# A change to a kernel

A Trainium2 kernel in raw Bass. Each change is traced through the code before it is run; then its result is given, and at the end why.

## The inputs

From the reference program:

~~~python
kernel_name = 'mk_conv_preact_d2_conv_nchw64_r2_a839ab'
~~~

The reference program's inputs, by name, type and shape:

~~~text
x: float32 [32, 32, 56, 56]
L0_conv_weight: float32 [32, 3136, 288]
L0_conv_bias: float32 [32, 3136]
L1_conv_W_emb: float32 [32, 32]
L1_conv_b_emb: float32 [32]
L1_conv_W_att: float32 [64, 1]
L1_conv_b_att: float32 [1]
L1_conv_W_conv: float32 [64, 32]
L1_conv_b_conv: float32 [32]
L1_conv_gamma: float32 [32]
L1_conv_beta: float32 [32]
~~~

## The kernel

This version passes the check below. Parts that the changes do not touch are left out, as marked.

~~~python
from contextlib import ExitStack
import concourse.bass as bass
from concourse import mybir
FP32 = mybir.dt.float32
U32 = mybir.dt.uint32
ALU = mybir.AluOpType
ACT = mybir.ActivationFunctionType
AX = mybir.AxisListType
BATCH, C, H, W = 32, 32, 56, 56
N = H * W
K = 3
IN_DIM = C * K * K
NEIGHBOURS = 16
P = 128
PER = P // C
GROUPS = BATCH // PER
HP, WP = H + 2, W + 2
EPS = 1e-5
CH = 448
NCH = N // CH
QN = N // PER
QH = H // PER
ROWLEN = C + 2
TCOLS = 112
TSTEP = N // TCOLS
def gate(engine, sem, value, passed):
    engine.wait_ge(sem, value)
    engine.sem_inc(passed, 1)
# ... lines 29 to 31 left out
        enter = stack.enter_context
# ... lines 33 to 43 left out
        cleared = enter(nc.semaphore("n0_cleared"))
        chain = enter(nc.semaphore("n0_chain"))
# ... lines 46 to 112 left out
def convolve(nc, weight, xg, conv):
# ... lines 114 to 116 left out
    with ExitStack() as stack:
        enter = stack.enter_context
# ... lines 119 to 122 left out
        ident = enter(nc.sbuf_tensor("ident_c", [P, P], FP32))
        w_ps = enter(nc.psum_tensor("w_ps", [P, 2, 512], FP32))
        conv_ps = enter(nc.psum_tensor("conv_ps", [P, 2, SLOTS, P], FP32))
# ... lines 126 to 130 left out
        turned = enter(nc.semaphore("c_turned"))
# ... lines 132 to 135 left out
        passed = enter(nc.semaphore("c_passed"))
# ... lines 137 to 151 left out
            def body(row, before, j, r, u):
                if u is None:
                    sp.wait_ge(multiplied, row * W + W)
                    for k in range(K):
                        sp.dma_start(windows[k:KC:K, r, :, :],
                                     xg_rows[:, bass.ds(row + k, PER, QH), :]).then_inc(win_loaded[r], 16)
                    return
                sp.wait_ge(turned, before + SLOTS)
                for q in range(PER):
                    at = (row * W + j * (2 * SLOTS) + (u * SLOTS + q * QN)) * IN_DIM
                    sp.dma_start(w_in[C * q:C * (q + 1), u, :, :].rearrange("o s i -> o (s i)"),
                                 weight_rows[:, bass.ds(at, SLOTS * IN_DIM)]).then_inc(w_loaded[u], 16)
# ... lines 164 to 180 left out
            def turn(before, s, u):
                pe.wait_ge(wt_ready, before + (s + 1))
                for k in range(K):
                    last = nc.tensor.transpose(w_ps[0:KC, s % 2, k * P:(k + 1) * P], w_in[:, u, s, k::K], ident[:])
                last.then_inc(turned, 1)
            def body(row, before, j, r, u):
                if u is None:
                    gate(pe, win_loaded[r], (row - r) * (8 * K) + 16 * K, passed)
                    return
                pe.wait_ge(w_loaded[u], (row * CHUNKS + j) * (16 * PER) + 16 * PER)
                turn(before, 0, u)
                pe.wait_ge(copied, (row * CHUNKS + j) * 2 + (u + 1))
                for s in range(SLOTS):
                    if s + 1 < SLOTS:
                        turn(before, s + 1, u)
                    pe.wait_ge(wt_ready, before + (s + 1 + WT_FREE))
                    for k in range(K):
                        x_k = windows[:, r, :, :].rearrange("p q (b w) -> p q b w", w=WP)[:, :, :, bass.ds(j * (2 * SLOTS) + (u * SLOTS + s + k), 1)]
                        last = nc.tensor.matmul(conv_ps[:, u, s, :], w_turned[:, s, k * P:(k + 1) * P], x_k,
                                                start=k == 0, stop=k == K - 1)
                    last.then_inc(multiplied, 1)
# ... lines 202 to 205 left out
            def body(row, before, j, r, u):
                if u is None:
                    return
                for s in range(SLOTS):
                    act.wait_ge(turned, before + (s + 1 + TURN_FREE))
                    act.wait_ge(multiplied, before + (s - SLOTS + 1 + MUL_FREE))
                    nc.scalar.activation(w_turned[:, s, :], w_ps[0:KC, s % 2, 0:K * P], ACT.Copy).then_inc(wt_ready, 1)
# ... lines 213 to 216 left out
            def body(row, before, j, r, u):
                if u is None:
                    return
                dve.wait_ge(multiplied, before + (SLOTS + MUL_FREE))
                for q in range(PER):
                    rows = slice(C * q, C * (q + 1))
                    last = nc.vector.tensor_copy(
                        conv_sb[rows, :, bass.ds(row * W + (j * (2 * SLOTS) + u * SLOTS), SLOTS)],
                        conv_ps[rows, u, :, C * q:C * q + BATCH].rearrange("p s b -> p b s"))
                last.then_inc(copied, 1)
            each_half(dve, body)
def prepare(nc, x, conv, bias, W_emb, W_att, feat, unit, base, half_sq, table):
    conv_rows, base_rows = conv.rearrange("b c n -> (b c) n"), base.rearrange("b c n -> (b c) n")
    x_rows = x.rearrange("b c h w -> (b c) (h w)")
    TBANK = 3
    TBANKS = -(-TSTEP // TBANK)
    TRING = 4
    TW = PER * ROWLEN
    STORES = 2 + 3 * PER
    with ExitStack() as stack:
        enter = stack.enter_context
# ... lines 238 to 253 left out
        table_ps = enter(nc.psum_tensor("table_ps", [P, TRING, 512], FP32))
        const_loaded = enter(nc.semaphore("p_const"))
        cleared = enter(nc.semaphore("p_cleared"))
        shares_made = enter(nc.semaphore("p_shares"))
        const_ready = enter(nc.semaphore("p_ready"))
        chain = enter(nc.semaphore("p_chain"))
        chain_act = enter(nc.semaphore("p_chain_act"))
# ... lines 261 to 359 left out
        def _(act):
            act.wait_ge(const_ready, 1)
            with act.Fori(0, GROUPS // 2) as i:
                for par in range(2):
# ... lines 364 to 369 left out
                    act.wait_ge(half_made, g * NCH + 1)
                    act.wait_ge(feat_ready, g + 1)
                    nc.scalar.activation(squares[:, :], feat_sb[:, par, :], ACT.Square,
                                         accum_out=col(par, sumsq)).then_inc(chain_act, 1)
# ... lines 374 to 376 left out
                    nc.scalar.activation(unit_sb[:, par, :], feat_sb[:, par, :], ACT.Copy,
# ... lines 378 to 384 left out
                    for c0, n in ((0, 4), (4, 3)):
                        act.wait_ge(half_made, g * NCH + (c0 + n + 1))
                        nc.scalar.activation(half_sb[:, c0 * CH:(c0 + n) * CH].rearrange("p (a b) -> p a b", b=CH),
                                             half_ps[0:PER, 0:n, 0:CH], ACT.Copy).then_inc(half_ready, 1)
                    act.sem_clear(chain_act)
        @block.tensor
        def _(pe):
            pe.wait_ge(const_loaded, 16 * (2 * PER + 2))
            nc.tensor.matmul(half_ps[:, 0, 0:2], w_emb_t[:].rearrange("k b c -> k (b c)"), w_att[:], start=True, stop=True).then_inc(shares_made, 1)
            pe.sem_inc(half_made, 1)
            pe.wait_ge(const_ready, 1)
            with pe.Fori(0, GROUPS // 2) as i:
                for par in range(2):
                    g = i * 2 + par
                    pe.wait_ge(feat_ready, g + 1)
                    for t in range(TBANKS):
# ... lines 401 to 404 left out
                        for k in range(t * TBANK, min((t + 1) * TBANK, TSTEP)):
                            at = (k - t * TBANK) * TW
                            last = nc.tensor.matmul(table_ps[0:TCOLS, t % TRING, at:at + TW],
                                                    feat_sb[:, par, k::TSTEP], to_table[:].rearrange("p b c -> p (b c)"),
                                                    start=True, stop=True)
                        last.then_inc(table_made, 1)
                    pe.wait_ge(squares_ready, g + 1)
                    for c in range(NCH):
                        pe.wait_ge(half_ready, g * 2 + (1 if c < 4 else 2))
                        nc.tensor.matmul(half_ps[0:PER, c % 4, 0:CH], halves[:], squares[:, c * CH:(c + 1) * CH],
                                         start=True, stop=True).then_inc(half_made, 1)
        @block.gpsimd
        def _(pool):
            pool.sem_inc(half_ready, 1)
            pool.sem_inc(table_ready, 1)
            pool.wait_ge(cleared, 1)
            nc.gpsimd.affine_select(out=to_table[:, :, 0:C], in_=to_table[:, :, 0:C], compare_op=ALU.not_equal, fill=1.0,
                                    base=0, pattern=[[-C, PER], [-1, C]], channel_multiplier=1).then_inc(cleared, 1)
            with pool.Fori(0, GROUPS // 2) as i:
                for par in range(2):
                    g = i * 2 + par
                    pool.wait_ge(stored[par], (i + 1) * (16 * STORES))
                    pool.dma_start(x1_sb[:, par, :], conv_rows[bass.ds(g * P, P), :]).then_inc(loaded[par], 16)
                    pool.dma_start(x_sb[:, par, :], x_rows[bass.ds(g * P, P), :]).then_inc(loaded[par], 16)
                    pool.wait_ge(feat_ready, g + 1)
                    nc.gpsimd.tensor_tensor(x_sb[:, par, :], x1_sb[:, par, :], feat_sb[:, par, :], ALU.add).then_inc(base_ready, 1)
TILES = PER * N // P
# ... lines 432 to 456 stand in the diff
    NB = len(BANKS)
    LAST = NB * BANK
    KD = C + 2
    F0 = 64
# ... lines 461 to 479 stand in the diff
        total = enter(nc.sbuf_tensor("total", [P, 2], FP32))
        inverse = enter(nc.sbuf_tensor("inverse", [P, 1], FP32))
        attn = enter(nc.sbuf_tensor("attn", [P, NEIGHBOURS], FP32))
        weighted = enter(nc.sbuf_tensor("weighted", [P, NEIGHBOURS, C], FP32))
        summed = enter(nc.sbuf_tensor("summed", [P, 2, C], FP32))
        y_sb = enter(nc.sbuf_tensor("y_sb", [C, 2, N], FP32))
        ident = enter(nc.sbuf_tensor("ident_a", [P, P], FP32))
# ... lines 487 to 490 left out
        att_bias = enter(nc.sbuf_tensor("att_bias", [P, 1], FP32))
        to_y = enter(nc.sbuf_tensor("to_y", [F0 + C, C], FP32))
        ps = enter(nc.psum_tensor("psum", [P, 8 * BANK], FP32))
        cleared = enter(nc.semaphore("a_cleared"))
# ... lines 495 to 498 left out
        ident_ready = enter(nc.semaphore("a_ident"))
        half0_loaded = enter(nc.semaphore("a_half0"))
        half1_loaded = enter(nc.semaphore("a_half1"))
        scored = enter(nc.semaphore("a_scored"))
        scores_in = enter(nc.semaphore("a_scores_in"))
# ... lines 504 to 509 stand in the diff
        pe_passed = enter(nc.semaphore("a_pe_passed"))
        dve_passed = enter(nc.semaphore("a_dve_passed"))
        near0a = enter(nc.semaphore("a_near0a"))
        near0b = enter(nc.semaphore("a_near0b"))
        near1a = enter(nc.semaphore("a_near1a"))
        near1b = enter(nc.semaphore("a_near1b"))
        logits_ready = enter(nc.semaphore("a_logits"))
        exp_ready = enter(nc.semaphore("a_exp"))
        summed_ready = enter(nc.semaphore("a_summed"))
        sums_turned = enter(nc.semaphore("a_turned"))
        sums_in = enter(nc.semaphore("a_sums_in"))
        y_made = enter(nc.semaphore("a_y_made"))
        y_in = enter(nc.semaphore("a_y_in"))
        y_stored0 = enter(nc.semaphore("a_y_stored0"))
        y_stored1 = enter(nc.semaphore("a_y_stored1"))
        chain = enter(nc.semaphore("a_chain"))
# ... lines 526 to 537 stand in the diff
                sp.dma_start(att_own[C:C + 1, :], b_att.rearrange("(k o) -> k o", o=1)).then_inc(const_loaded, 16)
                sp.dma_start(att_other[0:C, :], W_att[C:2 * C, :]).then_inc(const_loaded, 16)
                sp.dma_start(to_y[0:C, :], W_conv[0:C, :]).then_inc(const_loaded, 16)
                sp.dma_start(to_y[C:C + 1, :], b_conv.rearrange("(o k) -> o k", o=1)).then_inc(const_loaded, 16)
                sp.dma_start(to_y[F0:F0 + C, :], W_conv[C:2 * C, :]).then_inc(const_loaded, 16)
            def load_half(g, half):
                sp.wait_ge(y_made, g * YG + (half + 1) * (YG // 2))
                cols = slice(half * 2 * N, (half + 1) * 2 * N)
                at = bass.ds(g * COLS + half * 2 * N, 2 * N)
# ... lines 547 to 583 stand in the diff
        def _(pe):
            pe.sem_inc(y_made, YG)
            pe.sem_inc(scored, STAGE_FREE)
            pe.wait_ge(const_loaded, 16 * 7)
            pe.wait_ge(spread_ready, 1)
            nc.tensor.matmul(ps[:, 0:1], spread[:], att_own[:], start=True, stop=False)
# ... lines 590 to 628 stand in the diff
            act.sem_inc(sums_in, SUMS_FREE)
            act.sem_inc(y_in, Y_FREE)
            for par in range(2):
# ... lines 632 to 668 stand in the diff
        def _(dve):
            dve.sem_inc(scores_free, SCORES_FREE)
            dve.sem_inc(near_free, NEAR_FREE)
            dve.sem_inc(sums_turned, SUMMED_FREE)
# ... lines 673 to 678 stand in the diff
            dve.wait_ge(const_loaded, 16 * 7)
# ... lines 680 to 763 stand in the diff
    out_rows = out.rearrange("b c h w -> (b c) (h w)")
    with ExitStack() as stack:
        enter = stack.enter_context
        y_all = enter(nc.sbuf_tensor("y_all", [P, GROUPS, N], FP32))
        base_sb = enter(nc.sbuf_tensor("base_sb", [P, 4, N], FP32))
        stats = enter(nc.sbuf_tensor("stats_o", [P, GROUPS * NCH, 6], FP32))
# ... lines 770 to 774 left out
        cleared = enter(nc.semaphore("o_cleared"))
        const_loaded = enter(nc.semaphore("o_const"))
        average_ready = enter(nc.semaphore("o_average"))
        chain = enter(nc.semaphore("o_chain"))
# ... lines 779 to 783 left out
        y_loaded = [enter(nc.semaphore(f"o_y{g}")) for g in range(GROUPS)]
        base_loaded = [enter(nc.semaphore(f"o_b{g}")) for g in range(GROUPS)]
        stored = [enter(nc.semaphore(f"o_s{g}")) for g in range(GROUPS)]
# ... lines 787 to 791 left out
        def _(sp):
            for b in range(PER):
                for i, src in enumerate((gamma, beta)):
                    sp.dma_start(affine[C * b:C * (b + 1), i:i + 1], src.rearrange("(c o) -> c o", o=1)).then_inc(const_loaded, 16)
            for g in range(GROUPS):
                sp.dma_start(y_all[:, g, :], y_rows[g * P:(g + 1) * P, :]).then_inc(y_loaded[g], 16)
            for g in range(GROUPS):
# ... lines 799 to 802 left out
        def _(pool):
            nc.gpsimd.memset(average[:], 0.0).then_inc(average_ready, 1)
            for n, d in enumerate(range(1 - PER, PER)):
                pool.wait_ge(average_ready, n + 1)
                nc.gpsimd.affine_select(out=average[:], in_=average[:], compare_op=ALU.not_equal, fill=1.0 / PER,
                                        base=C * d, pattern=[[-1, P]], channel_multiplier=1).then_inc(average_ready, 1)
            for g in range(GROUPS):
                pool.wait_ge(added, g + 1)
                pool.dma_start(out_rows[g * P:(g + 1) * P, :], y_all[:, g, :]).then_inc(stored[g], 16)
            for g in range(GROUPS):
                pool.wait_ge(stored[g], 16)
        @block.vector
        def _(dve):
            steps = [0]
            def link(instruction):
                steps[0] += 1
                instruction.then_inc(chain, 1)
                dve.wait_ge(chain, steps[0])
            link(nc.vector.memset(col(eps), EPS))
            for g in range(GROUPS):
                dve.wait_ge(y_loaded[g], 16)
                for c in range(NCH):
                    nc.vector.bn_stats(stats[:, g * NCH + c, :], y_all[:, g, c * CH:(c + 1) * CH]).then_inc(chain, 1)
                    steps[0] += 1
            dve.wait_ge(chain, steps[0])
            link(nc.vector.bn_aggr(moments[:], stats[:].rearrange("p a b -> p (a b)")))
            dve.sem_inc(cleared, 1)
            dve.wait_ge(averaged, 1)
            link(nc.vector.tensor_copy(col(mean), average_ps[:, 0:1]))
            link(nc.vector.tensor_tensor(col(dev), moments[:, 0:1], col(mean), ALU.subtract))
            link(nc.vector.tensor_tensor(col(second), col(dev), col(dev), ALU.mult))
            link(nc.vector.tensor_tensor(col(second), col(second), moments[:, 1:2], ALU.add))
# ... lines 835 to 863 left out
def build(nc, x, weight, bias, W_emb, b_emb, W_att, b_att, W_conv, b_conv, gamma, beta, out):
    xg = nc.dram_tensor("xg", [C, HP, BATCH, WP], FP32).ap()
    conv, base, y = (nc.dram_tensor(name, [BATCH, C, N], FP32).ap() for name in ("conv", "base", "y"))
    feat, unit = (nc.dram_tensor(name, [C, BATCH * N], FP32).ap() for name in ("feat", "unit"))
    half_sq = nc.dram_tensor("half_sq", [BATCH * N], FP32).ap()
    table = nc.dram_tensor("table", [BATCH * N, ROWLEN], FP32).ap()
# ... lines 870 to 894 left out
~~~

## The check

Each version is built for the chip and then run in the instruction-level simulator with its race detector on. The run must end, and the outputs must be finite and agree with the reference within bounds. A version can fail by a data race, a semaphore race, a deadlock, NaN or inf, wrong values, a read of memory that it has not written, or a refusal by the build. The simulator fills memory that was never written with NaN and refuses most reads of bytes that still belong to an earlier tile.

## Change 1, to the kernel above

~~~diff
--- before.py
+++ after.py
@@ -432,25 +432,39 @@
 HALF_TILES = TILES // 2
 TAIL = N % P
 FULL = N // P
-TURN_LAG = 3
-ATT_LAG = 2
+ROW_LAG = 1
+ATT_LAG = 3
+EXP_LAG = 4
+TURN_LAG = 4
 PEEL = 4
-def each_tile(engine, body, between=None):
-    for half in range(2):
-        first = half * HALF_TILES
-        b = 2 * half
-        for k in range(first, first + PEEL):
-            body(k, k % 2, k // 2, b)
-        if between is not None:
-            between(half)
+def each_tile(engine, body, between):
+    def start(g, half):
+        for k in range(half * HALF_TILES, half * HALF_TILES + PEEL):
+            body(g, k, k % 2, k // 2, 2 * half)
+        between(g, half)
+    def others(g, half):
+        first, b = half * HALF_TILES, 2 * half
         for k0, count, batch in ((first + PEEL, FULL - PEEL, b), (first + FULL, 1, None), (first + FULL + 1, FULL, b + 1)):
             if batch is None:
-                body(k0, k0 % 2, k0 // 2, (b, b + 1))
+                body(g, k0, k0 % 2, k0 // 2, (b, b + 1))
                 continue
             with engine.Fori(0, count // 2) as i:
                 for u in range(2):
                     k = k0 + u
-                    body(i * 2 + k, k % 2, i + k // 2, batch)
+                    body(g, i * 2 + k, k % 2, i + k // 2, batch)
+    def rest(g):
+        others(g, 0)
+        start(g, 1)
+        others(g, 1)
+    start(0, 0)
+    with engine.Fori(0, GROUPS - 1) as g:
+        rest(g)
+        start(g + 1, 0)
+    rest(GROUPS - 1)
+def begun(g, k, lag):
+    return not (isinstance(g, int) and isinstance(k, int) and g * TILES + k < lag)
+def earlier(k, lag):
+    return k - lag + TILES if isinstance(k, int) and k < lag else k - lag
 def attend(nc, feat, unit, half_sq, table, W_emb, b_emb, W_att, b_att, W_conv, b_conv, y):
     BANK = 512
     BANKS = [(c, min(BANK, N - c)) for c in range(0, N, BANK)]
@@ -461,19 +475,34 @@
     LOADS = 4
     COLS = PER * N
     H8 = NEIGHBOURS // 2
+    PART = 224
+    PARTS = N // PART
+    PASSED = NEIGHBOURS
+    FLAG = LAST + BANK - 1
     NEVER = -3.0e38
+    ALL = GROUPS * TILES
+    OWN_LAG = 2
     with ExitStack() as stack:
         enter = stack.enter_context
         queries = enter(nc.sbuf_tensor("queries", [KD, 2, P], FP32))
         points = enter(nc.sbuf_tensor("points", [KD, COLS], FP32))
         hidden = enter(nc.sbuf_tensor("hidden", [F0 + C, COLS], FP32))
         scores = enter(nc.sbuf_tensor("scores", [P, 2, N], FP32))
-        best = enter(nc.sbuf_tensor("best", [P, 2, NEIGHBOURS], FP32))
-        place = enter(nc.sbuf_tensor("place", [P, 2, NEIGHBOURS], U32))
+        found = enter(nc.sbuf_tensor("found", [P, PARTS, H8], FP32))
+        rest = enter(nc.sbuf_tensor("rest", [P, PARTS * H8], FP32))
+        best = enter(nc.sbuf_tensor("best", [P, NEIGHBOURS + 1], FP32))
+        doubt = enter(nc.sbuf_tensor("doubt", [P, 2], FP32))
+        ones = enter(nc.sbuf_tensor("ones", [P, 1], FP32))
+        doubts = enter(nc.sbuf_tensor("doubts", [1, 1], U32))
+        place = enter(nc.sbuf_tensor("place", [P, NEIGHBOURS], U32))
+        placed = enter(nc.sbuf_tensor("placed", [P, NEIGHBOURS], FP32))
+        swap = enter(nc.sbuf_tensor("swap", [P, NEIGHBOURS], FP32))
+        own_place = enter(nc.sbuf_tensor("own_place", [P, TILES], FP32))
+        own_number = enter(nc.sbuf_tensor("own_number", [P, TILES], U32))
         row = enter(nc.sbuf_tensor("row", [P, 2, NEIGHBOURS], U32))
-        first_row = enter(nc.sbuf_tensor("first_row", [P, 6], FP32))
+        batch_row = enter(nc.sbuf_tensor("batch_row", [P, TILES], FP32))
         near = enter(nc.sbuf_tensor("near", [P, 2, NEIGHBOURS, ROWLEN], FP32))
-        share = enter(nc.sbuf_tensor("share", [P, TILES], FP32))
+        own = enter(nc.sbuf_tensor("own", [P, TILES, ROWLEN], FP32))
         logit = enter(nc.sbuf_tensor("logit", [P, 2, 2, NEIGHBOURS], FP32))
         top = enter(nc.sbuf_tensor("top", [P, 1], FP32))
         expd = enter(nc.sbuf_tensor("expd", [P, 2, NEIGHBOURS], FP32))
@@ -504,6 +533,11 @@
         staged0 = enter(nc.semaphore("a_staged0"))
         staged1 = enter(nc.semaphore("a_staged1"))
         scores_free = enter(nc.semaphore("a_scores_free"))
+        doubt_ready = enter(nc.semaphore("a_doubt"))
+        doubts_made = enter(nc.semaphore("a_doubts_made"))
+        doubts_in = enter(nc.semaphore("a_doubts_in"))
+        own_in = enter(nc.semaphore("a_own_in"))
+        numbered = enter(nc.semaphore("a_numbered"))
         rows_ready = enter(nc.semaphore("a_rows_ready"))
         near_free = enter(nc.semaphore("a_near_free"))
         pool_passed = enter(nc.semaphore("a_pool_passed"))
@@ -526,12 +560,12 @@
         block = enter(nc.Block())
         half_loaded, near_in, y_stored = [half0_loaded, half1_loaded], [(near0a, near0b), (near1a, near1b)], [y_stored0, y_stored1]
         staged = [staged0, staged1]
-        STAGE_FREE, SCORES_FREE, BANKS_FREE, NEAR_FREE, SUMMED_FREE, SUMS_FREE, Y_FREE = 2 * NB, 2, NB, 2, 2, 1, 1
+        STAGE_FREE, SCORES_FREE, BANKS_FREE, NEAR_FREE, SUMMED_FREE, SUMS_FREE, Y_FREE = 2 * NB, 2, NB, 2, 2, 4, 1
         YG = PER * NCH
         half_sq_row = half_sq.rearrange("(o n) -> o n", o=1)
         @block.sync
         def _(sp):
-            sp.wait_ge(cleared, 8)
+            sp.wait_ge(cleared, 9)
             with nc.allow_non_contiguous_dma(reason="a few small weights"):
                 sp.dma_start(emb_bias[0:C, :], b_emb.rearrange("(k o) -> k o", o=1)).then_inc(const_loaded, 16)
                 sp.dma_start(att_own[0:C, :], W_att[0:C, :]).then_inc(const_loaded, 16)
@@ -547,37 +581,33 @@
                 sp.dma_start(points[0:C, cols], unit[:, at]).then_inc(half_loaded[half], 16)
                 sp.dma_start(hidden[0:C, cols], feat[:, at]).then_inc(half_loaded[half], 16)
                 sp.dma_start(points[C:C + 1, cols], half_sq_row[:, at]).then_inc(half_loaded[half], 16)
-                with nc.allow_non_contiguous_dma(reason="one number of each table row"):
-                    sp.dma_start(share[:, half * HALF_TILES:(half + 1) * HALF_TILES],
-                                 table[at, C + 1].rearrange("(k p) -> p k", p=P)).then_inc(half_loaded[half], 16)
-            def group(g, last):
-                def body(k, par, pair, batch):
-                    tile = g * TILES + k
-                    sp.wait_ge(scored, tile * NB + (STAGE_FREE - NB))
-                    sp.dma_start(queries[0:C, par, :], unit[:, bass.ds(tile * P, P)]).then_inc(staged[par], 16)
-                    sp.dma_start(queries[C + 1:C + 2, par, :], half_sq_row[:, bass.ds(tile * P, P)]).then_inc(staged[par], 16)
-                def between(half):
-                    if half == 0:
-                        load_half(g, 1)
-                    elif not last:
-                        load_half(g + 1, 0)
-                each_tile(sp, body, between)
+                with nc.allow_non_contiguous_dma(reason="a table row for each partition"):
+                    sp.dma_start(own[:, half * HALF_TILES:(half + 1) * HALF_TILES, :],
+                                 table[at, :].rearrange("(k p) c -> p k c", p=P)).then_inc(half_loaded[half], 16)
+            def body(g, k, par, pair, batch):
+                tile = g * TILES + k
+                sp.wait_ge(scored, tile * NB + (STAGE_FREE - NB))
+                sp.dma_start(queries[0:C, par, :], unit[:, bass.ds(tile * P, P)]).then_inc(staged[par], 16)
+                sp.dma_start(queries[C + 1:C + 2, par, :], half_sq_row[:, bass.ds(tile * P, P)]).then_inc(staged[par], 16)
+            def between(g, half):
+                if half == 0:
+                    load_half(g, 1)
+                elif not isinstance(g, int):
+                    load_half(g + 1, 0)
             load_half(0, 0)
-            with sp.Fori(0, GROUPS - 1) as g:
-                group(g, False)
-            group(GROUPS - 1, True)
+            each_tile(sp, body, between)
         @block.gpsimd
         def _(pool):
-            pool.wait_ge(cleared, 8)
+            nc.gpsimd.iota(own_number[:], [[P, TILES]], base=0, channel_multiplier=1).then_inc(numbered, 1)
+            pool.wait_ge(cleared, 9)
             nc.gpsimd.affine_select(out=ident[:], in_=ident[:], compare_op=ALU.not_equal, fill=1.0, base=0,
                                     pattern=[[-1, P]], channel_multiplier=1).then_inc(ident_ready, 1)
             with pool.Fori(0, GROUPS * TILES // 2) as i:
                 for par in range(2):
                     tile = i * 2 + par
                     pool.wait_ge(near_free, tile + 1)
-                    for j in range(NEIGHBOURS):
-                        if j % H8 == 0:
-                            gate(pool, rows_ready, tile * 2 + (j // H8 + 1), pool_passed)
+                    gate(pool, rows_ready, tile + 1, pool_passed)
+                    for j in range(1, NEIGHBOURS):
                         pool.indirect_dma_start(near[:, par, j, :], None, table[:, :],
                                                 bass.IndirectOffsetOnAxis(ap=row[:, par, j:j + 1], axis=0)).then_inc(near_in[par][j // H8], 16)
         @block.tensor
@@ -590,39 +620,51 @@
             nc.tensor.matmul(ps[:, 0:1], spread[:], att_other[:], start=False, stop=True).then_inc(bias_made, 1)
             pe.wait_ge(const_ready, 1)
             pe.wait_ge(ident_ready, 1)
-            with pe.Fori(0, GROUPS) as g:
-                def turn(k, par):
-                    tile = g * TILES + k
-                    pe.wait_ge(summed_ready, tile + 1)
-                    pe.wait_ge(sums_in, tile + SUMS_FREE)
-                    nc.tensor.transpose(ps[0:C, LAST:LAST + P], summed[:, par, :], ident[:]).then_inc(sums_turned, 1)
-                def convolve_1x1(half):
-                    turned = TILES if half else HALF_TILES + PEEL - TURN_LAG
-                    pe.wait_ge(sums_in, g * TILES + (turned + SUMS_FREE))
-                    for c in range(2 * NCH):
-                        at = half * 2 * N + c * CH
-                        pe.wait_ge(y_in, g * YG + (half * (YG // 2) + c + Y_FREE))
-                        nc.tensor.matmul(ps[0:C, LAST:LAST + CH], to_y[:], hidden[:, at:at + CH],
-                                         start=True, stop=True).then_inc(y_made, 1)
-                    gate(pe, y_in, g * YG + ((half + 1) * (YG // 2) + Y_FREE), pe_passed)
-                def body(k, par, pair, batch):
-                    tile = g * TILES + k
-                    if isinstance(k, int) and k in (0, HALF_TILES):
-                        pe.wait_ge(half_loaded[k // HALF_TILES], g * (16 * LOADS) + 16 * LOADS)
-                    pe.wait_ge(staged[par], (g * (TILES // 2) + pair) * 32 + 32)
-                    parts = [(0, P, batch)] if isinstance(batch, int) else [(0, TAIL, batch[0]), (TAIL, P - TAIL, batch[1])]
-                    for c, (at, width) in enumerate(BANKS):
-                        gate(pe, scores_in, tile * NB + (c + 1), pe_passed)
-                        for r0, rows, b in parts:
-                            last = nc.tensor.matmul(ps[r0:r0 + rows, at:at + width], queries[:, par, r0:r0 + rows],
-                                                    points[:, b * N + at:b * N + at + width], start=True, stop=True)
-                        last.then_inc(scored, 1)
-                    if not isinstance(k, int) or k >= TURN_LAG:
-                        turn(k - TURN_LAG, (par + TURN_LAG) % 2)
-                each_tile(pe, body, lambda half: convolve_1x1(0) if half else None)
-                for k in range(TILES - TURN_LAG, TILES):
-                    turn(k, k % 2)
-                convolve_1x1(1)
+            def add_doubts(tile):
+                gate(pe, doubt_ready, tile + 1, pe_passed)
+                gate(pe, sums_in, tile + (SUMS_FREE - TURN_LAG + 1), pe_passed)
+                for i in range(2):
+                    last = nc.tensor.matmul(ps[0:1, FLAG:FLAG + 1], ones[:], doubt[:, i:i + 1], start=i == 0, stop=i == 1)
+                last.then_inc(doubts_made, 1)
+                gate(pe, doubts_in, tile + 1, pe_passed)
+            def turn(tile, par):
+                pe.wait_ge(summed_ready, tile + 1)
+                pe.wait_ge(sums_in, tile + SUMS_FREE)
+                nc.tensor.transpose(ps[0:C, LAST:LAST + P], summed[:, par, :], ident[:]).then_inc(sums_turned, 1)
+            def convolve_1x1(g, half):
+                pe.wait_ge(sums_in, g * TILES + ((half + 1) * HALF_TILES + SUMS_FREE))
+                for c in range(2 * NCH):
+                    at = half * 2 * N + c * CH
+                    pe.wait_ge(y_in, g * YG + (half * (YG // 2) + c + Y_FREE))
+                    nc.tensor.matmul(ps[0:C, LAST:LAST + CH], to_y[:], hidden[:, at:at + CH],
+                                     start=True, stop=True).then_inc(y_made, 1)
+                gate(pe, y_in, g * YG + ((half + 1) * (YG // 2) + Y_FREE), pe_passed)
+            def body(g, k, par, pair, batch):
+                tile = g * TILES + k
+                if isinstance(k, int) and k in (0, HALF_TILES):
+                    gate(pe, half_loaded[k // HALF_TILES], g * (16 * LOADS) + 16 * LOADS, pe_passed)
+                pe.wait_ge(staged[par], (g * (TILES // 2) + pair) * 32 + 32)
+                parts = [(0, P, batch)] if isinstance(batch, int) else [(0, TAIL, batch[0]), (TAIL, P - TAIL, batch[1])]
+                for c, (at, width) in enumerate(BANKS):
+                    gate(pe, scores_in, tile * NB + (c + 1), pe_passed)
+                    for r0, rows, b in parts:
+                        last = nc.tensor.matmul(ps[r0:r0 + rows, at:at + width], queries[:, par, r0:r0 + rows],
+                                                points[:, b * N + at:b * N + at + width], start=True, stop=True)
+                    last.then_inc(scored, 1)
+                if begun(g, k, 1):
+                    add_doubts(tile - 1)
+                if begun(g, k, TURN_LAG):
+                    turn(tile - TURN_LAG, (par + TURN_LAG) % 2)
+            def between(g, half):
+                if half:
+                    convolve_1x1(g, 0)
+                elif not isinstance(g, int):
+                    convolve_1x1(g - 1, 1)
+            each_tile(pe, body, between)
+            add_doubts(ALL - 1)
+            for tile in range(ALL - TURN_LAG, ALL):
+                turn(tile, tile % 2)
+            convolve_1x1(GROUPS - 1, 1)
         @block.scalar
         def _(act):
             act.sem_inc(scores_in, BANKS_FREE)
@@ -632,37 +674,58 @@
                 act.sem_inc(y_stored[par], 16)
             act.wait_ge(bias_made, 1)
             nc.scalar.activation(att_bias[:], ps[:, 0:1], ACT.Copy).then_inc(const_ready, 1)
-            with act.Fori(0, GROUPS) as g:
-                def finish(k, par):
-                    tile = g * TILES + k
-                    act.wait_ge(logits_ready, tile + 1)
-                    nc.scalar.activation(expd[:, par, :], logit[:, par, 1, :], ACT.Exp,
-                                         accum_out=total[:, par:par + 1]).then_inc(exp_ready, 1)
-                    act.wait_ge(sums_turned, tile + (1 + SUMMED_FREE))
-                    nc.scalar.activation(hidden[F0:F0 + C, bass.ds(k * P, P)], ps[0:C, LAST:LAST + P],
-                                         ACT.Copy).then_inc(sums_in, 1)
-                def store_y(half):
-                    for b in range(2):
-                        act.wait_ge(y_stored[b], g * 32 + (half + 1) * 16)
-                        for c in range(NCH):
-                            made = half * (YG // 2) + b * NCH + c + 1
-                            act.wait_ge(y_made, g * YG + (made + YG))
-                            nc.scalar.activation(y_sb[:, b, c * CH:(c + 1) * CH], ps[0:C, LAST:LAST + CH], ACT.Copy).then_inc(y_in, 1)
-                        act.wait_ge(y_in, g * YG + (made + Y_FREE))
-                        act.dma_start(y[bass.ds(g * PER + (2 * half + b), 1), :, :].rearrange("o c n -> (o c) n"),
-                                      y_sb[:, b, :]).then_inc(y_stored[b], 16)
-                def body(k, par, pair, batch):
-                    tile = g * TILES + k
-                    act.wait_ge(scores_free, tile + (SCORES_FREE - 1))
-                    for c, (at, width) in enumerate(BANKS):
-                        act.wait_ge(scored, tile * NB + (c + 1 + STAGE_FREE))
-                        nc.scalar.activation(scores[:, par, at:at + width], ps[:, at:at + width], ACT.Copy).then_inc(scores_in, 1)
-                    if not isinstance(k, int) or k >= TURN_LAG:
-                        finish(k - TURN_LAG, (par + TURN_LAG) % 2)
-                each_tile(act, body, lambda half: store_y(0) if half else None)
-                for k in range(TILES - TURN_LAG, TILES):
-                    finish(k, k % 2)
-                store_y(1)
+            def copy_doubts(tile):
+                act.wait_ge(doubts_made, tile + 1)
+                nc.scalar.activation(doubts[:], ps[0:1, FLAG:FLAG + 1], ACT.Copy).then_inc(doubts_in, 1)
+            def copy_own(tile, k, par):
+                act.wait_ge(near_free, tile + 1)
+                nc.scalar.activation(near[:, par, 0:1, :], own[:, bass.ds(k, 1), :], ACT.Copy).then_inc(own_in, 1)
+            def exponentiate(tile, par):
+                act.wait_ge(logits_ready, tile + 1)
+                nc.scalar.activation(expd[:, par, :], logit[:, par, 1, :], ACT.Exp,
+                                     accum_out=total[:, par:par + 1]).then_inc(exp_ready, 1)
+            def finish(tile, k):
+                act.wait_ge(sums_turned, tile + (1 + SUMMED_FREE))
+                nc.scalar.activation(hidden[F0:F0 + C, bass.ds(k * P, P)], ps[0:C, LAST:LAST + P],
+                                     ACT.Copy).then_inc(sums_in, 1)
+            def store_y(g, half):
+                for b in range(2):
+                    act.wait_ge(y_stored[b], g * 32 + (half + 1) * 16)
+                    for c in range(NCH):
+                        made = half * (YG // 2) + b * NCH + c + 1
+                        act.wait_ge(y_made, g * YG + (made + YG))
+                        nc.scalar.activation(y_sb[:, b, c * CH:(c + 1) * CH], ps[0:C, LAST:LAST + CH], ACT.Copy).then_inc(y_in, 1)
+                    act.wait_ge(y_in, g * YG + (made + Y_FREE))
+                    act.dma_start(y[bass.ds(g * PER + (2 * half + b), 1), :, :].rearrange("o c n -> (o c) n"),
+                                  y_sb[:, b, :]).then_inc(y_stored[b], 16)
+            def body(g, k, par, pair, batch):
+                tile = g * TILES + k
+                if begun(g, k, EXP_LAG):
+                    exponentiate(tile - EXP_LAG, (par + EXP_LAG) % 2)
+                act.wait_ge(scores_free, tile + (SCORES_FREE - 1))
+                for c, (at, width) in enumerate(BANKS):
+                    act.wait_ge(scored, tile * NB + (c + 1 + STAGE_FREE))
+                    nc.scalar.activation(scores[:, par, at:at + width], ps[:, at:at + width], ACT.Copy).then_inc(scores_in, 1)
+                if begun(g, k, 1):
+                    copy_doubts(tile - 1)
+                if begun(g, k, TURN_LAG):
+                    finish(tile - TURN_LAG, earlier(k, TURN_LAG))
+                if begun(g, k, OWN_LAG):
+                    copy_own(tile - OWN_LAG, earlier(k, OWN_LAG), par)
+            def between(g, half):
+                if half:
+                    store_y(g, 0)
+                elif not isinstance(g, int):
+                    store_y(g - 1, 1)
+            each_tile(act, body, between)
+            for lag in range(TURN_LAG, 0, -1):
+                exponentiate(ALL - lag, lag % 2)
+                if lag == TURN_LAG:
+                    copy_doubts(ALL - 1)
+                finish(ALL - lag, TILES - lag)
+                if lag > OWN_LAG:
+                    copy_own(ALL - (lag - OWN_LAG), TILES - (lag - OWN_LAG), lag % 2)
+            store_y(GROUPS - 1, 1)
             for b in range(2):
                 act.wait_ge(y_stored[b], 16 + 32 * GROUPS)
         @block.vector
@@ -673,6 +736,7 @@
             for t, value in ((ident, 0.0), (emb_bias, 1.0), (att_own, 0.0), (att_other, 0.0), (to_y, 0.0)):
                 nc.vector.memset(t[:], value).then_inc(cleared, 1)
             nc.vector.memset(spread[:], 1.0).then_inc(chain, 1)
+            nc.vector.memset(ones[:], 1.0).then_inc(cleared, 1)
             nc.vector.memset(queries[C:C + 2, :, :], -1.0).then_inc(cleared, 1)
             nc.vector.memset(points[C:C + 2, :], -1.0).then_inc(cleared, 1)
             nc.vector.memset(hidden[C:F0, :], 1.0).then_inc(cleared, 1)
@@ -680,84 +744,162 @@
             dve.wait_ge(chain, 1)
             nc.vector.tensor_scalar(spread[:], spread[:], emb_bias[:, 0:1], None, ALU.mult).then_inc(spread_ready, 1)
             dve.sem_clear(chain)
-            columns = [(0, 0), (0, 1), (1, 1), (2, 2), (2, 3), (3, 3)]
-            for i, (low, high) in enumerate(columns):
-                nc.vector.memset(first_row[0:TAIL, i:i + 1], float(low * N)).then_inc(chain, 1)
-                nc.vector.memset(first_row[TAIL:P, i:i + 1], float(high * N)).then_inc(chain, 1)
-            dve.wait_ge(chain, 2 * len(columns))
+            for k0, k1, rows, b in ((0, FULL + 1, slice(0, P), 0), (FULL, FULL + 1, slice(TAIL, P), 1),
+                                    (FULL + 1, HALF_TILES, slice(0, P), 1)):
+                for half in range(2):
+                    at = half * HALF_TILES
+                    dve.wait_ge(chain, 1) if rows.start else None
+                    nc.vector.memset(batch_row[rows, at + k0:at + k1], float((2 * half + b) * N)).then_inc(chain, 1)
+            dve.wait_ge(numbered, 1)
+            dve.wait_ge(chain, 6)
+            nc.vector.tensor_tensor(own_place[:], own_number[:], batch_row[:], ALU.subtract).then_inc(chain, 1)
+            dve.wait_ge(chain, 7)
             dve.sem_clear(chain)
             dve.wait_ge(const_ready, 1)
-            with dve.Fori(0, GROUPS) as g:
-                steps = [0]
-                def step(instruction):
-                    instruction.then_inc(chain, 1)
-                    steps[0] += 1
-                    return steps[0]
-                def logits(k, par, pair):
-                    tile = g * TILES + k
-                    for part in near_in[par]:
-                        dve.wait_ge(part, (g * (TILES // 2) + pair + 1) * (16 * H8))
-                    raw, shifted = logit[:, par, 0, :], logit[:, par, 1, :]
-                    n = step(nc.vector.tensor_scalar(raw, near[:, par, :, C], share[:, bass.ds(k, 1)], att_bias[:, 0:1],
-                                                      ALU.add, ALU.add))
-                    dve.wait_ge(chain, n)
-                    n = step(nc.vector.scalar_tensor_tensor(raw, raw, 0.1, raw, ALU.mult, ALU.max))
-                    dve.wait_ge(chain, n)
-                    n = step(nc.vector.reduce_max(top[:], raw, AX.X))
-                    dve.wait_ge(chain, n)
-                    nc.vector.tensor_scalar(shifted, raw, top[:, 0:1], None, ALU.subtract).then_inc(logits_ready, 1)
-                def sums(k, par):
-                    tile = g * TILES + k
-                    dve.wait_ge(exp_ready, tile + 1)
-                    n = step(nc.vector.reciprocal(inverse[:], total[:, par:par + 1]))
-                    dve.wait_ge(chain, n)
-                    n = step(nc.vector.tensor_scalar(attn[:], expd[:, par, :], inverse[:, 0:1], None, ALU.mult))
-                    dve.wait_ge(chain, n)
-                    n = step(nc.vector.tensor_tensor(weighted[:], near[:, par, :, 0:C],
-                                                     attn[:].rearrange("p (k o) -> p k o", o=1).to_broadcast([P, NEIGHBOURS, C]), ALU.mult))
-                    dve.wait_ge(chain, n)
-                    dve.sem_inc(near_free, 1)
-                    dve.wait_ge(sums_turned, tile + (SUMMED_FREE - 1))
-                    nc.vector.tensor_reduce(summed[:, par, :], weighted[:].rearrange("p k c -> p c k"), AX.X, ALU.add).then_inc(summed_ready, 1)
-                def clear_chain():
-                    dve.wait_ge(chain, steps[0])
-                    dve.sem_clear(chain)
-                    steps[0] = 0
-                def body(k, par, pair, batch):
-                    tile = g * TILES + k
-                    lagged = not isinstance(k, int) or k >= ATT_LAG
-                    column = columns.index((batch, batch) if isinstance(batch, int) else batch)
-                    s = scores[:, par, :]
-                    gate(dve, scores_in, tile * NB + (NB + BANKS_FREE), dve_passed)
-                    n = step(nc.vector.max(best[:, par, 0:H8], s))
-                    if lagged:
-                        logits(k - ATT_LAG, par, pair - 1)
-                    dve.wait_ge(chain, n)
-                    n = step(nc.vector.max_index(place[:, par, 0:H8], best[:, par, 0:H8], s))
-                    dve.wait_ge(chain, n)
-                    nc.vector.tensor_scalar(row[:, par, 0:H8], place[:, par, 0:H8], first_row[:, column:column + 1], None,
-                                            ALU.add).then_inc(rows_ready, 1)
-                    if lagged:
-                        sums(k - ATT_LAG, par)
-                    n = step(nc.vector.match_replace(s, best[:, par, 0:H8], s, NEVER))
-                    dve.wait_ge(chain, n)
-                    n = step(nc.vector.max(best[:, par, H8:], s))
-                    dve.wait_ge(chain, n)
-                    n = step(nc.vector.max_index(place[:, par, H8:], best[:, par, H8:], s))
-                    dve.wait_ge(chain, n)
-                    dve.sem_inc(scores_free, 1)
-                    nc.vector.tensor_scalar(row[:, par, H8:], place[:, par, H8:], first_row[:, column:column + 1], None,
-                                            ALU.add).then_inc(rows_ready, 1)
+            steps = [0]
+            def step(instruction):
+                instruction.then_inc(chain, 1)
+                steps[0] += 1
+                return steps[0]
+            def clear_chain():
+                dve.wait_ge(chain, steps[0])
+                dve.sem_clear(chain)
+                steps[0] = 0
+            def rows_placed():
+                return step(nc.vector.tensor_copy(placed[:], place[:]))
+            def rows_distance(n):
+                dve.wait_ge(chain, n)
+                return step(nc.vector.tensor_scalar(swap[:], placed[:], -1.0, placed[:, 0:1], ALU.mult, ALU.add))
+            def rows_swap(n, k):
+                dve.wait_ge(chain, n)
+                return step(nc.vector.scalar_tensor_tensor(swap[:], placed[:], own_place[:, bass.ds(k, 1)], swap[:],
+                                                           ALU.is_equal, ALU.mult))
+            def rows_out(n, k, par):
+                dve.wait_ge(chain, n)
+                nc.vector.scalar_tensor_tensor(row[:, par, :], placed[:], batch_row[:, bass.ds(k, 1)], swap[:],
+                                               ALU.add, ALU.add).then_inc(rows_ready, 1)
+            def await_near(par, pair):
+                for part, count in zip(near_in[par], (H8 - 1, H8)):
+                    gate(dve, part, pair * (16 * count) + 16 * count, dve_passed)
+            def logits_raw(tile, k, par):
+                dve.wait_ge(own_in, tile + 1)
+                return step(nc.vector.tensor_scalar(logit[:, par, 0, :], near[:, par, :, C], own[:, bass.ds(k, 1), C + 1],
+                                                    att_bias[:, 0:1], ALU.add, ALU.add))
+            def logits_leaky(n, par):
+                raw = logit[:, par, 0, :]
+                dve.wait_ge(chain, n)
+                return step(nc.vector.scalar_tensor_tensor(raw, raw, 0.1, raw, ALU.mult, ALU.max))
+            def logits_top(n, par):
+                dve.wait_ge(chain, n)
+                return step(nc.vector.reduce_max(top[:], logit[:, par, 0, :], AX.X))
+            def logits_out(n, par):
+                dve.wait_ge(chain, n)
+                nc.vector.tensor_scalar(logit[:, par, 1, :], logit[:, par, 0, :], top[:, 0:1], None,
+                                        ALU.subtract).then_inc(logits_ready, 1)
+            def sums_inverse(tile, par):
+                dve.wait_ge(exp_ready, tile + 1)
+                return step(nc.vector.reciprocal(inverse[:], total[:, par:par + 1]))
+            def sums_attention(n, par):
+                dve.wait_ge(chain, n)
+                return step(nc.vector.tensor_scalar(attn[:], expd[:, par, :], inverse[:, 0:1], None, ALU.mult))
+            def sums_weighted(n, par):
+                dve.wait_ge(chain, n)
+                return step(nc.vector.tensor_tensor(weighted[:], near[:, par, :, 0:C],
+                                                    attn[:].rearrange("p (k o) -> p k o", o=1).to_broadcast([P, NEIGHBOURS, C]), ALU.mult))
+            def sums_out(n, tile, par):
+                dve.wait_ge(chain, n)
+                dve.sem_inc(near_free, 1)
+                dve.wait_ge(sums_turned, tile + (SUMMED_FREE - 1))
+                nc.vector.tensor_reduce(summed[:, par, :], weighted[:].rearrange("p k c -> p c k"), AX.X, ALU.add).then_inc(summed_ready, 1)
+            def body(g, k, par, pair, batch):
+                tile = g * TILES + k
+                rows_due, attention_due = begun(g, k, ROW_LAG), begun(g, k, ATT_LAG)
+                row_k, att_k, other = earlier(k, ROW_LAG), earlier(k, ATT_LAG), 1 - par
+                att_tile = tile - ATT_LAG
+                s = scores[:, par, :]
+                def search(*parts):
+                    for c in parts:
+                        n = step(nc.vector.max(found[:, c, :], s[:, c * PART:(c + 1) * PART]))
+                    return n
+                gate(dve, scores_in, tile * NB + (NB + BANKS_FREE), dve_passed)
+                search(0)
+                if rows_due:
+                    n = rows_placed()
+                search(1)
+                if rows_due:
+                    n = rows_distance(n)
+                search(2)
+                if rows_due:
+                    n = rows_swap(n, row_k)
+                search(3)
+                if attention_due:
+                    await_near(other, g * (TILES // 2) + pair - 2 + par)
+                if rows_due:
+                    rows_out(n, row_k, other)
+                search(4)
+                if attention_due:
+                    n = logits_raw(att_tile, att_k, other)
+                search(5)
+                if attention_due:
+                    n = logits_leaky(n, other)
+                search(6)
+                if attention_due:
+                    n = logits_top(n, other)
+                search(7)
+                if attention_due:
+                    logits_out(n, other)
+                search(8, 9, 10)
+                if attention_due:
+                    n = sums_inverse(att_tile, other)
+                search(11)
+                if attention_due:
+                    n = sums_attention(n, other)
+                all_found = search(12, 13)
+                if attention_due:
+                    n = sums_weighted(n, other)
+                found_all = found[:].rearrange("p a b -> p (a b)")
+                dve.wait_ge(chain, all_found)
+                eight = step(nc.vector.max(best[:, 0:H8], found_all))
+                if attention_due:
+                    sums_out(n, att_tile, other)
+                dve.wait_ge(chain, eight)
+                n = step(nc.vector.match_replace(rest[:], best[:, 0:H8], found_all, NEVER))
+                step(nc.vector.reduce_max(best[:, PASSED:PASSED + 1], found[:, :, H8 - 1], AX.X))
+                dve.wait_ge(chain, n)
+                n = step(nc.vector.max(best[:, H8:NEIGHBOURS], rest[:]))
+                dve.wait_ge(chain, n)
+                nc.vector.tensor_tensor(doubt[:], best[:, H8::H8], best[:, H8 - 1:NEIGHBOURS:H8], ALU.is_ge).then_inc(doubt_ready, 1)
+                step(nc.vector.max_index(place[:, 0:H8], best[:, 0:H8], s))
+                before = steps[0]
+                gate(dve, doubts_in, tile + 1, dve_passed)
+                in_doubt = dve.value_load(doubts[0:1, 0:1], min_val=0, max_val=2 * P)
+                dve.wait_ge(chain, before)
+                with dve.If(in_doubt > 0):
+                    nc.vector.match_replace(s, best[:, 0:H8], s, NEVER).then_inc(chain, 1)
+                    dve.wait_ge(chain, before + 1)
+                    nc.vector.max(best[:, H8:NEIGHBOURS], s).then_inc(chain, 1)
+                    dve.wait_ge(chain, before + 2)
+                    nc.vector.max_index(place[:, H8:], best[:, H8:NEIGHBOURS], s).then_inc(chain, 1)
+                with dve.Else():
+                    nc.vector.max_index(place[:, H8:], best[:, H8:NEIGHBOURS], s).then_inc(chain, 3)
+                steps[0] += 3
+                dve.wait_ge(chain, steps[0])
+                dve.sem_inc(scores_free, 1)
+                clear_chain()
+                if isinstance(k, int) and k == 0 and not isinstance(g, int):
+                    dve.wait_ge(rows_ready, g * TILES)
+                    step(nc.vector.tensor_scalar(batch_row[:], batch_row[:], float(PER * N), None, ALU.add))
                     clear_chain()
-                each_tile(dve, body)
-                for k in range(TILES - ATT_LAG, TILES):
-                    logits(k, k % 2, k // 2)
-                    sums(k, k % 2)
-                dve.wait_ge(chain, steps[0])
-                dve.wait_ge(rows_ready, g * (2 * TILES) + 2 * TILES)
-                nc.vector.tensor_scalar(first_row[:], first_row[:], float(PER * N), None, ALU.add).then_inc(chain, 1)
-                steps[0] += 1
-                clear_chain()
+            each_tile(dve, body, lambda g, half: None)
+            n = rows_swap(rows_distance(rows_placed()), TILES - 1)
+            for tile in range(ALL - ATT_LAG, ALL):
+                k, par = tile - ALL + TILES, tile % 2
+                await_near(par, tile // 2)
+                if tile == ALL - ATT_LAG:
+                    rows_out(n, TILES - 1, 1)
+                logits_out(logits_top(logits_leaky(logits_raw(tile, k, par), par), par), par)
+                n = sums_attention(sums_inverse(tile, par), par)
+                sums_out(sums_weighted(n, par), tile, par)
 def normalise_output(nc, y, base, gamma, beta, out):
     y_rows = y.rearrange("b c n -> (b c) n")
     base_rows = base.rearrange("b c n -> (b c) n")
~~~

### Trace

1. Hunks in order.
- `each_tile` gains `g` and splits into start/others/rest; lags become ROW 1, ATT 3, EXP 4, TURN 4, with helpers `begun` and `earlier`.
- Buffers: `found`, `rest`, `best` (17 wide), `doubt`, `ones`, `doubts`, `place`, `placed`, `swap`, `own_place`, `own_number`, `batch_row`, `own` added or reshaped; `share`, `first_row` gone.
- Five semaphores added; SUMS_FREE goes 1 to 4; `cleared` goes 8 to 9.
- sync: `own` replaces `share`, hooks take `g`.
- gpsimd: an iota, one `rows_ready` per tile, gathers j = 1..15.
- tensor: `add_doubts` into ps column FLAG; turns cross group ends.
- scalar: `copy_doubts`, `copy_own`, earlier exponentials.
- vector: search in 14 parts, own-row swap, If/Else.

2. Constants. N = 3136, TILES = 98, HALF_TILES = 49, TAIL = 64, FULL = 24, NB = 7, LAST = 3584, FLAG = 4095, ALL = 784. A half is 4 + 20 + 1 + 24 = 49 tiles. `start(0, 0)`, seven trips of rest(g) and start(g+1, 0), then rest(7): 784 bodies. In loop bodies k starts at 4, so lags of at most 4 are always begun there.

3. Space. `own` is 98*34*4 = 13328 bytes per partition; the rest adds under 2.5 KB. The visible buffers (`points`, `hidden` 50176 each, `scores`, `y_sb` 25088 each) bring the sum to about 175 KB, well under 208.

4. Loads. `load_half(1, 0)` is issued in between(0, 1), waiting `y_made` 28 + 14, which is convolve(0, 0). That waits `sums_in` 49 + 4, so tiles 0..48 have passed logits, sums and turn; every reader of `own` half 0 is done. Half 1 follows convolve(g, 1) at start(g+1, 0), after turn of k = 97 at k = 3. First read of `own`: `copy_own(0)` on ScalarE at body 2, behind `scored`, behind PE's gate on `half_loaded` 64 (four DMAs of 16). VectorE reads it behind `own_in`.

5. Does FLAG collide with other use of bank 7? The PSUM page of the Trainium skill says two engines on one bank and quadrant collide whatever the column. `add_doubts(t)` gates `sums_in` at t + (4 - 4 + 1) = t + 1; with 4 free that means tiles 0..t-4 are evacuated. At PE body t+1 the last turn issued was t-4. Its own read is fenced by `gate(pe, doubts_in, tile + 1, pe_passed)`, and convolutions end on a `y_in` gate. The pair start/stop is issued back to back, so `first_mm` clears no open group.

6. Cycle hunt, middle tile T. ScalarE body T waits logits(T-4), made in VectorE body T-1; that needs `own_in` T-3 (ScalarE body T-2), near(T-4) (rows out in VectorE body T-3), and exp(T-4), which ScalarE issues before anything else in body T. VectorE body T-1 ends on `doubts_in` T: PE adds at body T after scoring T; ScalarE copies at body T after its score copies, needing `scores_free` for T-2 only. `copy_own(T-2)` needs sums(T-4), in VectorE body T-1. No cycle.

7. First and last trips. Tile 0: ScalarE body 1 needs `scores_free` 2, the initial value; `add_doubts(0)` comes at PE body 1. Tail: exponentiate(780), copy_doubts(783), finish(780), copy_own(782); then exp(781), finish(781), copy_own(783), whose near_free 784 means sums(781). VectorE's tail makes 781 first. Parities lag%2 match 784 - lag.

8. near and row. `await_near` pair: tile 2m gives m-2, tile 2m+1 gives m-1, both (tile-3)//2. Counts are 7 and 8 gathers, matching j 1..7 and 8..15. `rows_out(T-1)` in body T overwrites the row buffer of T-3, whose gathers `await_near` has just awaited. In the tail the same precedes rows_out(783). Column 0 is never gathered; `near[:, par, 0:1, :]` is written by ScalarE instead, behind `near_free`.

9. Values. `own_number` is p + 128k, minus `batch_row` gives the place inside the batch. At the column equal to the own place, `swap` adds placed[0] - placed, so the first choice moves there and the own row takes column 0. The softmax sum ignores order. `batch_row` grows by 12544 at k = 0 for g = 1..7, after rows_out of k = 97 and `wait_ge(rows_ready, g * TILES)`.

10. Search. Eight best of each of 14 parts; doubt is raised if best[8] >= best[7] or the largest eighth best[16] >= best[15]. Then the If runs the old exact path on `s`. Both branches add 3 to `chain`, matching `steps[0] += 3`. best[16] is written before the max whose step is waited; a later count on this queue covers it, as ScalarE/VectorE queues are strict FIFO per the skill's PSUM page. `doubts` is U32, at most 256, inside max_val.

11. Reuse of single buffers. `weighted`: exp_ready(T) follows finish(T-1) on ScalarE, which follows the reduction of T-1. `placed` and `swap`: later counted steps are waited by `clear_chain`. `top`: exp_ready intervenes. `doubt`: the doubts_in gate intervenes.

12. Startup `batch_row`. Memsets run half 0, half 1 over k 0..24 (chain 1, 2), then rows 64..127 of column 24 and of 73, each behind `dve.wait_ge(chain, 1)`. Is the write of column 73 ordered after memset 2? The wait names only memset 1. Memset 3 stands between them on one FIFO queue and both are writes by one pipe, so the values come out right. Whether the detector reports an in-order write after write on one engine, the Trainium skill does not say. This stays open. Readers wait chain 6.

13. Builder. `cleared` counts 5 + ones + 3 = 9. `then_inc(chain, 3)` on an engine instruction and one `value_load` per traced body are new; the skill's overview page gives compute increments as 1, and nothing printed shows a refusal. A minor risk.

14. Weighing. Lags, counts, bank 7 and buffer reuse agree. The riskiest new access is the FLAG column in the turns' bank, closed by `gate(pe, sums_in, tile + (SUMS_FREE - TURN_LAG + 1), pe_passed)`. What could overturn a pass is the startup write of column 73, as a reported race; a build refusal ranks after it. The forecast is a pass, with moderate confidence.

Verdict before the run: it passes the check (chance of passing: 60 in 100).

### Result

The version failed with a data race.

~~~text
RaceCondition: Single-core race (core 0)
WRITE(batch_row) without proper synchronization with prior op WRITE(batch_row) which is DVE instruction #1083, but this WRITE is only synchronized with DVE instructions through #1082.
Prior Instruction I-6732 : DVE Memset out=[dt.float32@batch_row_set+49:[[98, 128], [1, 25]]] mode=Const constant=1170472960  update:S[a_chain]++1
Current Instruction I-6736 : DVE Memset wait:S[a_chain]>=1 out=[dt.float32@batch_row_set+6345:[[98, 64], [1, 1]]] mode=Const constant=1175650304  update:S[a_chain]++1
~~~

## Trying a fix

Step 12 of the trace left this open. I-6732, DVE #1083, is its memset 2, columns 49 to 73. I-6736 starts at 6345 = 64*98 + 73, that column's upper rows. Its a_chain wait of 1 covers only #1082; a wait that repairs this must count memset 2.

~~~diff
--- before.py
+++ after.py
@@ -749,5 +749,5 @@
                 for half in range(2):
                     at = half * HALF_TILES
-                    dve.wait_ge(chain, 1) if rows.start else None
+                    dve.wait_ge(chain, 2) if rows.start else None
                     nc.vector.memset(batch_row[rows, at + k0:at + k1], float((2 * half + b) * N)).then_inc(chain, 1)
             dve.wait_ge(numbered, 1)
~~~

Both upper-row memsets now follow the two full-height ones. The second increment precedes either wait, so no deadlock arises, and the third comes after the first such wait. The totals 6 and 7, and all buffer sizes, stay as they are. What remains is a later fault that this startup race hid: the FLAG column, the If with its increment of 3, or buffer reuse on VectorE. The walk finds none, but much was never reached. Chance of passing: 72 in 100.

The patched version passed the check.

The run confirms that a count of 2 closes the race and that nothing behind it fails the check; the patched version was not run on a chip. The wait is a real semaphore order; by the held model given below, a trn2 chip already keeps that order without it. Column 24 needs only a count of 1, so `half + 1` in the same wait would ask no more than needed. The forecast's "the two full-height ones" are memsets 1 and 2; the third entry, `slice(0, P)`, adds two more, on other columns.

## Why change 1 failed

The rule that decides the case comes from the message: for the check, program order on the Vector engine does not order two overlapping writes, so the later one must come after a wait that shows the earlier one complete, or after an explicit drain. Before the change this setup had no such pair. The `first_row` memsets split each column into `0:TAIL` and `TAIL:P`, and `dve.wait_ge(chain, 2 * len(columns))` stood before any use.

On a chip (not run), the skill's held model for trn2 says the column 24 memset, whose output starts in quadrant 2 after one starting in quadrant 0, waits for all earlier Vector instructions. By that model only the checker objects.

The trace in hindsight. Step 12 reached the exact pair and noted "The wait names only memset 1". It then assumed that a FIFO queue makes the values right, left the checker's view open, and step 14 still forecast a pass. For the check, FIFO gives these two memsets issue order only. The Vector engine page warns that its drain does not make a same-engine read-after-write safe, and the code itself points to the rule: the author put a wait before the overwrites, and almost every dependent Vector pair goes through `dve.wait_ge(chain, n)`. Counting that wait against two earlier memsets settles it as a reported race.

If the chip's outcome was wanted, the held model of that page, not one pipe, was the argument.

Step 10 rightly says that a later count covers `best[16]`, and gives FIFO as its reason. The count itself shows it too: the later `max` returns a total that needs the `reduce_max` increment too. Step 13's risks, `then_inc(chain, 3)` and `value_load`, stand in the patched version and were not refused.

To carry over. When a setup loop writes a buffer and later overwrites part of it on the same engine, match each overwrite to the write it overlaps and check that some semaphore wait or explicit drain before the overwrite covers that write, since a constant wait may cover only the first trip.
